# A change to a kernel

A Trainium2 kernel in raw Bass. Each change is traced through the code before it is run; then its result is given, and at the end why.

## The inputs

The reference program's inputs, by name, type and shape:

~~~text
x: float32 [16, 256, 256]
ctx_1024: float32 [16, 120, 256]
mask_Bx1xSxS2_ik1: int32 [16, 1, 256, 120]
L0_attn_pos_emb: float32 [2048, 256]
L0_attn_global_memory: float32 [1, 64, 256]
L0_attn_conv_w: float32 [256, 256, 4]
L0_attn_conv_b: float32 [256]
L0_attn_gate_w: float32 [512, 256]
L0_attn_gate_b: float32 [256]
L0_attn_out_w: float32 [256, 256]
L0_attn_out_b: float32 [256]
L0_xattn_Wq: float32 [256, 256]
L0_xattn_Wk: float32 [256, 256]
L0_xattn_Wv: float32 [256, 256]
L0_xattn_Wo: float32 [256, 256]
L0_ffn_router_w: float32 [8, 256]
L0_ffn_w1: float32 [8, 512, 256]
L0_ffn_w2: float32 [8, 256, 512]
L0_ffn_w3: float32 [8, 512, 256]
~~~

## The kernel

This version passes the check below. Parts that the changes do not touch are left out, as marked.

~~~python
from contextlib import ExitStack
import numpy as np
import concourse.bass as bass
from concourse import mybir
F32 = mybir.dt.float32
BF16 = mybir.dt.bfloat16
I32 = mybir.dt.int32
U32 = mybir.dt.uint32
ALU = mybir.AluOpType
ACT = mybir.ActivationFunctionType
AX_X = mybir.AxisListType.X
P = 128
D = 256
DT = D // P
H = 16
HD = D // H
HU = H // DT
NB = 16
S = 256
# ... lines 20 to 23 left out
KX = 120
# ... lines 25 to 33 left out
SCALE = 1.0 / float(np.sqrt(HD))
Q_PARTS = (0, 0, 0, 1, 1, 2)
K_PARTS = (0, 1, 2, 0, 1, 0)
SLOTS = len(Q_PARTS)
KS = SLOTS * HD
class Memory:
    def __init__(self, nc, a, ctx):
        self.nc, self.a, self.ctx = nc, a, ctx
        self.xres = self.sb("xres", [P, TILES, D])
        self.ident = self.sb("ident", [P, P])
        self.neg_ident = self.sb("neg_ident", [P, P], BF16)
        self.eps = self.sb("eps", [P, 4])
        self.scores = [self.ps(f"ps_scores{i}", [P, HU, P]) for i in range(2)]
        self.turn = self.ps("ps_turn", [P, HU, P])
        self.half = [self.turn[:, 4 * g:4 * g + 4, :] for g in range(2)]
        self.out = self.ps("ps_out", [P, 4, P])
        self.misc = self.ps("ps_misc", [P, 512])
    def sb(self, name, shape, dt=F32, ctx=None):
        return (ctx or self.ctx).enter_context(self.nc.sbuf_tensor(name, shape, dt))
    def ps(self, name, shape):
        return self.ctx.enter_context(self.nc.psum_tensor(name, shape, F32))
    def sem(self, name):
        return self.ctx.enter_context(self.nc.semaphore(name))
def build(nc, a):
    with ExitStack() as ctx:
        m = Memory(nc, a, ctx)
        with ExitStack() as c:
            self_attention(m, c)
        m.w1s = m.sb("w1s", [P, E * DT, HID])
        m.w3s = m.sb("w3s", [P, E * DT, HID])
        m.w2s = m.sb("w2s", [P, E * HT, D])
        with ExitStack() as c:
            cross_attention(m, c)
        with ExitStack() as c:
            experts(m, c)
def self_attention(m, ctx):
    nc, a = m.nc, m.a
    sb = lambda n, s, dt=F32: m.sb(n, s, dt, ctx)
    sem = lambda n: m.sem("sa_" + n)
    UPR = 2 * DT * NT
    OPR = UPR // 2
    R = 2
    NP = NB // R
    GK = 3 * G
    pos = sb("pos", [P, NT, D])
    conv_w = sb("conv_w", [P, DT, CK, D])
    conv_b = sb("conv_b", [P, D])
    gate_w = sb("gate_w", [P, 2 * DT, D])
    gate_b = sb("gate_b", [P, DT])
    out_w = sb("out_w", [P, DT, D])
    out_b = sb("out_b", [P, D])
    memory = sb("memory", [P, D])
    w = [sb(f"w{i}", [P, NT, D]) for i in range(4)]
    wT = sb("wT", [P, DT, R, S])
    wp = sb("wp", [P, 3, DT, R, S], BF16)
    rest = sb("rest", [P, DT, S])
    gn = sb("gn", [P, D])
    gT = sb("gT", [P, DT, GK])
    gp = sb("gp", [P, 3, DT, GK], BF16)
    grest = sb("grest", [P, DT, GK])
    qs = [sb(f"qs{i}", [KS, H, R, S], BF16) for i in range(2)]
    ks = [sb(f"ks{i}", [KS, H, R, S], BF16) for i in range(2)]
    gs = [sb(f"gs{i}", [KS, H, GK], BF16) for i in range(2)]
    vl = [sb(f"vl{i}", [P, NT, H, 2 * HD]) for i in range(2)]
    vg = [sb(f"vg{i}", [P, H, 2 * HD]) for i in range(2)]
    stats = [sb(f"stats{i}", [P, NT, 6]) for i in range(2)]
    mv = [sb(f"mv{i}", [P, NT, 2]) for i in range(2)]
    rstd = [sb(f"rstd{i}", [P, NT, 1]) for i in range(2)]
    rec = [sb(f"rec{i}", [P, H, 1]) for i in range(2)]
    att = [[sb(f"att{n}{kind}", [P, D]) for kind in range(2)] for n in range(NT)]
    attT = sb("attT", [P, 2 * DT, S])
    tanhT = sb("tanhT", [P, DT, S])
    diffT = sb("diffT", [P, DT, S])
    mixT = sb("mixT", [P, DT, S])
    probs = [sb(f"sa_probs{i}", [P, HU, P]) for i in range(2)]
    rowmax = [sb(f"sa_rowmax{i}", [P, HU], BF16) for i in range(2)]
    outT = [sb(f"sa_outT{i}", [P, 4, P]) for i in range(2)]
    w_scr = [nc.dram_tensor(f"w_scr{i}", [3, D, R * S], BF16, kind="Internal").ap() for i in range(2)]
    g_scr = [nc.dram_tensor(f"g_scr{i}", [3, D, GK], BF16, kind="Internal").ap() for i in range(2)]
    x_first, first_in, const_in = sem("x_first"), sem("first_in"), sem("const_in")
    x_in = [sem("x_in0"), sem("x_in1")]
    pool_set, dve_set, bias_set = sem("pool_set"), sem("dve_set"), sem("bias_set")
    stats_done, mv_done, rstd_done, norm_done, w_done = (
        sem(n) for n in ("stats_done", "mv_done", "rstd_done", "norm_done", "w_done"))
    wT_made, wT_read, w_first, w_split = (sem(n) for n in ("wT_made", "wT_read", "w_first", "w_split"))
    row0_stored, row0_stacked, w_stored, w_stacked = (
        sem(n) for n in ("row0_stored", "row0_stacked", "w_stored", "w_stacked"))
    vl_done, xb_done, vg_done = sem("vl_done"), sem("xb_done"), sem("vg_done")
    mem_made, mem_read, conv_made, conv_read, gT_made, gT_read = (
        sem(n) for n in ("mem_made", "mem_read", "conv_made", "conv_read", "gT_made", "gT_read"))
    g_first, g_split, g_stored, g_stacked = (sem(n) for n in ("g_first", "g_split", "g_stored", "g_stacked"))
    scored, maxed, shifted, exped, valued, out_copied = (
        sem(n) for n in ("scored", "maxed", "shifted", "exped", "valued", "out_copied"))
    back_made, rec_done, back_read, att_made, att_read = (
        sem(n) for n in ("back_made", "rec_done", "back_read", "att_made", "att_read"))
    gate_made, diff_done, tanh_done, half_done, mixed, proj_made, proj_read = (
        sem(n) for n in ("gate_made", "diff_done", "tanh_done", "half_done", "mixed", "proj_made", "proj_read"))
    N_FIRST, N_CONST = 2 * 16, 9 * 16
    side = [m.half[i].rearrange("p a b -> p (a b)") for i in range(2)]
    def unit(s):
        return s // 4, s // 2 % 2, s % 2
    def sync_program(sp):
        x_t = a["x"].rearrange("b (n p) d -> p (b n) d", p=P)
        def load_x(p):
            t = R * NT * p
# ... lines 139 to 155 stand in the diff
            sp.wait_ge(w_stacked, 192 * p)
            sp.dma_start(w_scr[i].rearrange("c (k p) t -> p c k t", p=P), wp[:].rearrange("p c k r t -> p c k (r t)"))\
                .then_inc(w_stored, 16)
# ... lines 159 to 166 stand in the diff
            if p > 0:
                sp.wait_ge(g_stacked, 96 * p)
            sp.dma_start(g_scr[i].rearrange("c (k p) t -> p c k t", p=P), gp[:]).then_inc(g_stored, 16)
# ... lines 170 to 176 stand in the diff
        sp.dma_start(m.xres[:, NT:2 * NT, :], x_t[:, NT:2 * NT, :]).then_inc(x_in[0], 16)
        load_x(1)
        stack_first_pair(0, row0_stored, row0_stacked)
        stack_first_pair(1, w_stored, w_stacked)
        stack_g(0)
        for p in range(1, NP):
            if p < NP - 1:
                load_x(p + 1)
            stack_w(p)
            stack_g(p)
    def gpsimd_program(pool):
        def deviations(c):
            i = c % 2
            pool.wait_ge(mv_done, NT * c + NT)
            if c > 1:
                pool.wait_ge(norm_done, NT * (c - 1))
            pool.tensor_scalar(rstd[i][:], mv[i][:, :, 1:2], EPS, None, ALU.add).then_inc(rstd_done, 1)
            pool.wait_ge(rstd_done, 2 * c + 1)
            pool.tensor_tensor(rstd[i][:], rstd[i][:], m.eps[:, 0:1].unsqueeze(1).broadcast_to((P, NT, 1)),
                               ALU.pow).then_inc(rstd_done, 1)
        def add_pos(c):
            pool.wait_ge(norm_done, NT * c + NT)
            pool.tensor_tensor(w[c % 4][:], w[c % 4][:], pos[:], ALU.add).then_inc(w_done, 1)
        def add_out_bias(c):
            x = m.xres[:, NT * c:NT * c + NT, :]
            pool.wait_ge(norm_done, NT * c + NT)
            pool.tensor_tensor(x, x, out_b[:].unsqueeze(1).broadcast_to((P, NT, D)), ALU.add).then_inc(xb_done, 1)
        def split_w(c):
            r = c % R
            pool.wait_ge(w_first, c + 1)
            if c > 0:
                pool.wait_ge(w_split, 3 * c)
            pool.tensor_tensor(rest[:], wT[:, :, r, :], wp[:, 0, :, r, :], ALU.subtract).then_inc(w_split, 1)
            pool.wait_ge(w_split, 3 * c + 1)
            pool.tensor_copy(wp[:, 1, :, r, :], rest[:]).then_inc(w_split, 1)
            pool.wait_ge(w_split, 3 * c + 2)
            pool.tensor_tensor(wp[:, 2, :, r, :], rest[:], wp[:, 1, :, r, :], ALU.subtract).then_inc(w_split, 1)
        def values_of(c):
            i, g = c % 2, slice(0, G) if c % R == 0 else slice(G, P)
            pool.wait_ge(w_done, c + 1)
            if c > 1:
                pool.wait_ge(valued, UPR * (c - 1))
            pool.tensor_copy(vl[i][:, :, :, 0:HD], w[c % 4][:].rearrange("p n (h d) -> p n h d", d=HD))\
                .then_inc(vl_done, 1)
            pool.wait_ge(conv_read, c // R + 1)
            pool.wait_ge(vl_done, c + 1)
            pool.tensor_copy(vg[i][g, :, 0:HD], gn[g, :].rearrange("p (h d) -> p h d", d=HD)).then_inc(vg_done, 1)
            pool.wait_ge(vg_done, c + 1)
        def split_g(p):
            pool.wait_ge(g_first, p + 1)
            pool.tensor_tensor(grest[:], gT[:], gp[:, 0, :, :], ALU.subtract).then_inc(g_split, 1)
            pool.wait_ge(g_split, 3 * p + 1)
            pool.tensor_copy(gp[:, 1, :, :], grest[:]).then_inc(g_split, 1)
            pool.wait_ge(g_split, 3 * p + 2)
            pool.tensor_tensor(gp[:, 2, :, :], grest[:], gp[:, 1, :, :], ALU.subtract).then_inc(g_split, 1)
        def difference(b):
            pool.wait_ge(att_read, NT * b + NT)
            if b > 0:
                pool.wait_ge(half_done, b)
            pool.tensor_tensor(diffT[:], attT[:, 0:DT, :], attT[:, DT:2 * DT, :], ALU.subtract).then_inc(diff_done, 1)
        pool.memset(m.eps[:, 0:1], -0.5).then_inc(pool_set, 1)
        pool.wait_ge(pool_set, 1)
        deviations(0)
        for i in range(2):
            pool.memset(vl[i][:], 1.0).then_inc(pool_set, 1)
            pool.memset(vg[i][:], 1.0).then_inc(pool_set, 1)
        pool.wait_ge(first_in, N_FIRST)
        pool.wait_ge(pool_set, 5)
        add_pos(0)
        deviations(1)
        add_pos(1)
        split_w(0)
        pool.wait_ge(const_in, N_CONST)
        pool.tensor_scalar(gate_b[:], gate_b[:], 0.5, None, ALU.mult).then_inc(bias_set, 1)
        split_w(1)
        pool.wait_ge(w_split, 6)
        pool.tensor_copy(vg[0][G:P, :, 0:HD], memory[G:P, :].rearrange("p (h d) -> p h d", d=HD)).then_inc(pool_set, 1)
        pool.wait_ge(pool_set, 6)
        pool.tensor_copy(vg[1][0:G, :, 0:HD], memory[0:G, :].rearrange("p (h d) -> p h d", d=HD)).then_inc(pool_set, 1)
        pool.wait_ge(pool_set, 7)
        split_g(0)
        values_of(0)
        deviations(2)
        add_pos(2)
        for c in range(3):
            add_out_bias(c)
        for b in range(NB + 1):
            ahead, nxt, even = b + 3 < NB, b // R + 1 < NP, b % R == 0
            if ahead:
                deviations(b + 3)
                add_pos(b + 3)
            if b + 1 < NB:
                values_of(b + 1)
            if nxt and even:
                split_w(b + 2)
            elif nxt:
                split_g(b // R + 1)
            if b > 0:
                difference(b - 1)
            if nxt and even:
                split_w(b + 3)
            if ahead:
                add_out_bias(b + 3)
    def tensor_program(pe):
        def turn_w(c, bank):
            pe.wait_ge(w_done, c + 1)
            for k in range(DT):
                for n in range(NT):
                    mm = pe.transpose(bank[:, k * S + n * P:k * S + (n + 1) * P], w[c % 4][:, n, k * P:(k + 1) * P],
                                      m.ident[:])
            mm.then_inc(wT_made, 1)
        def compress(p):
            taps = [(k, t) for k in range(DT) for t in range(CK)]
            pe.wait_ge(wT_read, R * p + R)
            for n, (k, t) in enumerate(taps):
                mm = pe.matmul(m.misc[:, 0:D], wT[:, k, :, :].rearrange("p r (g t) -> p t (r g)", t=CK)[:, t, :],
                               conv_w[:, k, t, :], start=(n == 0), stop=(n == len(taps) - 1))
            mm.then_inc(conv_made, 1)
        def turn_g(p):
            pe.wait_ge(conv_read, p + 1)
            for k in range(DT):
                mm = pe.transpose(m.misc[:, k * P:(k + 1) * P], gn[:, k * P:(k + 1) * P], m.ident[:])
            mm.then_inc(gT_made, 1)
        def scores(b, s):
            n, kind, f = unit(s)
            p, r, U = b // R, b % R, UPR * b + s
            i = p % 2
            ps = m.scores[s % 2]
            keys = (lambda h: gs[i][:, f * HU + h, r * G:r * G + P]) if kind else \
                (lambda h: ks[i][:, f * HU + h, r, n * P:(n + 1) * P])
            queries = lambda h: qs[i][:, f * HU + h, r, n * P:(n + 1) * P]
            if s == 0 and b == 0:
                pe.wait_ge(row0_stacked, 192)
            elif s == 0:
                pe.wait_ge(w_stacked, 192 * p + 192)
            if s == 2:
                pe.wait_ge(g_stacked, 96 * p + 96)
            if U > 1:
                pe.wait_ge(exped, U - 1)
            for h in range(HU):
                mm = pe.matmul(ps[:, h, :], keys(h), queries(h), start=(h % 4 == 0), stop=False,
                               skip_group_check=True)
            if kind:
                pe.wait_ge(maxed, U)
                for h in range(HU):
                    mm = pe.matmul(m.turn[:, h, :], queries(h), keys(h), start=(h % 4 == 0), stop=(h % 4 == 3),
                                   skip_group_check=True)
            mm.then_inc(scored, 1)
        def subtract_max(b, s):
            pe.wait_ge(maxed, UPR * b + s + 1)
            for h in range(HU):
                mm = pe.matmul(m.scores[s % 2][:, h, :], rowmax[s % 2][:, h:h + 1].broadcast_to((P, P)),
                               m.neg_ident[:], start=False, stop=(h % 4 == 3), skip_group_check=True)
            mm.then_inc(shifted, 1)
        def values(b, s):
            n, kind, f = unit(s)
            i, U = b % 2, UPR * b + s
            if s == 0:
                pe.wait_ge(vl_done, b + 1)
                pe.wait_ge(vg_done, b + 1)
            if f == 0 and U > 0:
                pe.wait_ge(out_copied, U // 2)
            pe.wait_ge(exped, U + 1)
            for h in range(HU):
                v = vg[i][:, f * HU + h, :] if kind else vl[i][:, n, f * HU + h, :]
                j = h % 4
                mm = pe.matmul(m.out[32 * j:32 * j + 32, 2 * f + h // 4, :], v, probs[s % 2][:, h, :], start=True,
                               stop=True, tile_position=(0, 32 * j), skip_group_check=True)
            mm.then_inc(valued, 1)
        def turn_back(b, n, kind, bank):
            o = OPR * b + 2 * n + kind
            pe.wait_ge(out_copied, o + 1)
            for g in range(4):
                mm = pe.transpose(bank[:, g * P:(g + 1) * P], outT[kind][:, g, :], m.ident[:])
            mm.then_inc(back_made, 1)
        def turn_att(b, n, bank):
            pe.wait_ge(back_read, OPR * b + 2 * n + 2)
            for kind in range(2):
                for k in range(DT):
                    c = (kind * DT + k) * P
                    mm = pe.transpose(bank[:, c:c + P], att[n][kind][:, k * P:(k + 1) * P], m.ident[:])
            mm.then_inc(att_made, 1)
        def gate(b):
            pe.wait_ge(att_read, NT * b + NT)
            for o in range(DT):
                for c in range(2 * DT):
                    mm = pe.matmul(m.misc[:, o * S:(o + 1) * S], gate_w[:, c, o * P:(o + 1) * P], attT[:, c, :],
                                   start=(c == 0), stop=(c == 2 * DT - 1))
            mm.then_inc(gate_made, 1)
        def project(b):
            pe.wait_ge(mixed, b + 1)
            for n in range(NT):
                for k in range(DT):
                    mm = pe.matmul(m.misc[:, n * D:(n + 1) * D], mixT[:, k, n * P:(n + 1) * P], out_w[:, k, :],
                                   start=(k == 0), stop=(k == DT - 1))
            mm.then_inc(proj_made, 1)
        pe.wait_ge(first_in, N_FIRST)
        turn_w(0, m.misc)
        turn_w(1, side[1])
        pe.wait_ge(const_in, N_CONST)
        for k in range(DT):
            mm = pe.transpose(side[0][:, k * G:(k + 1) * G], memory[0:G, k * P:(k + 1) * P], m.ident[0:G, 0:G])
        mm.then_inc(mem_made, 1)
        compress(0)
        turn_g(0)
        pe.wait_ge(dve_set, 1)
        scores(0, 0)
        for b in range(NB + 1):
            p = b // R
            some, more, old, even, nxt = b < NB, b < NB - 1, b > 0, b % R == 0, b // R + 1 < NP
            if some:
                subtract_max(b, 0)
                scores(b, 1)
            if old:
                turn_back(b - 1, 1, 0, side[1])
                values(b - 1, UPR - 1)
            if some:
                subtract_max(b, 1)
                if old:
                    pe.wait_ge(att_read, NT * (b - 1) + 1)
# ... lines 397 to 474 left out
    def scalar_program(act):
# ... lines 476 to 481 left out
        def first_w(c):
            p = c // R
            act.wait_ge(wT_read, c + 1)
            if p > 0:
                act.wait_ge(w_stored, 16 * p)
            if p == 1:
                act.wait_ge(row0_stored, 16)
            act.copy(wp[:, 0, :, c % R, :], wT[:, :, c % R, :]).then_inc(w_first, 1)
        def copy_gT(p):
            act.wait_ge(gT_made, p + 1)
            if p > 0:
                act.wait_ge(g_split, 3 * p)
# ... lines 494 to 496 left out
            if p > 0:
                act.wait_ge(g_stored, 16 * p)
            act.copy(gp[:, 0, :, :], gT[:]).then_inc(g_first, 1)
# ... lines 500 to 580 left out
    def vector_program(dve):
# ... lines 582 to 614 left out
        def divide(b, n, kind, bank):
# ... lines 616 to 620 left out
            dve.reciprocal(rec[kind][:], sums[:, :, HD:HD + 1]).then_inc(rec_done, 1)
# ... lines 622 to 624 left out
            dve.tensor_tensor(att[n][kind][:].rearrange("p (h d) -> p h d", d=HD), sums[:, :, 0:HD],
                              rec[kind][:].broadcast_to((P, H, HD)), ALU.mult).then_inc(back_read, 1)
# ... lines 627 to 648 left out
        add_conv_bias(0)
        apply_norm(2)
        maxima(0, 0)
        for b in range(NB + 1):
            some, more, old, even = b < NB, b < NB - 1, b > 0, b % R == 0
            ahead, nxt = b + 3 < NB, b // R + 1 < NP
            if some:
                maxima(b, 1)
            if old:
                divide(b - 1, 1, 0, side[1])
            if ahead:
                normalise(b + 3)
            if some:
                maxima(b, 2)
            if ahead:
                apply_norm(b + 3)
            if some:
                maxima(b, 3)
            if old:
                divide(b - 1, 1, 1, m.misc[:])
            if some:
                maxima(b, 4)
            if some:
                maxima(b, 5)
                divide(b, 0, 0, side[0])
            if some:
                maxima(b, 6)
            if old:
                mix_row(b - 1)
            if nxt and even:
                add_conv_bias(b // R + 1)
            if some:
                maxima(b, 7)
                divide(b, 0, 1, m.misc[:])
            if more:
                maxima(b + 1, 0)
            if old:
                residual(b - 1)
    with nc.Block() as block:
        block.sync(sync_program)
        block.gpsimd(gpsimd_program)
        block.tensor(tensor_program)
        block.scalar(scalar_program)
        block.vector(vector_program)
def cross_attention(m, ctx):
    nc, a = m.nc, m.a
    sb = lambda n, s, dt=F32: m.sb(n, s, dt, ctx)
    sem = lambda n: m.sem("xa_" + n)
    UPR = DT * NT
    wq, wk, wv, wo = (sb(n + "_sb", [P, DT, D]) for n in ("WqT", "WkT", "WvT", "WoT"))
    masked_score = sb("masked_score", [P, 1])
    xn = sb("xn", [P, NT, D])
    nT = sb("nT", [P, DT, S])
    ctx_n = [sb(f"ctx_n{i}", [KX, D]) for i in range(2)]
    cT = [sb(f"cT{i}", [P, DT, KX]) for i in range(2)]
    qT = sb("qT", [P, DT, S])
    qp = sb("qp", [P, 3, DT, S], BF16)
    kT = sb("kT", [P, DT, KX])
    kp = sb("kp", [P, 3, DT, KX], BF16)
    rest = sb("xrest", [P, DT, S])
    qs = [sb(f"xqs{i}", [KS, H, S], BF16) for i in range(2)]
    ks = [sb(f"xks{i}", [KS, H, KX], BF16) for i in range(2)]
    vx = [sb(f"vx{i}", [KX, H, 2 * HD]) for i in range(2)]
    mask = [sb(f"mask{i}", [P, NT, KX], I32) for i in range(2)]
    zero = [sb(f"zero{i}", [P, NT, KX], I32) for i in range(2)]
    stats = sb("xstats", [P, NT, 6])
    mv = sb("xmv", [P, NT, 2])
    rstd = sb("xrstd", [P, NT, 1])
    rec = sb("xrec", [P, H, 1])
    att = sb("xatt", [P, D])
    attT = sb("xattT", [P, DT, P])
    probs = [sb(f"xa_probs{i}", [P, HU, P]) for i in range(2)]
    probsT = [sb(f"xa_probsT{i}", [P, HU, P]) for i in range(2)]
    rowmax = [sb(f"xa_rowmax{i}", [P, HU], BF16) for i in range(2)]
    outT = [sb(f"xa_outT{i}", [P, 4, P]) for i in range(2)]
    q_scr = [nc.dram_tensor(f"q_scr{i}", [3, D, S], BF16, kind="Internal").ap() for i in range(2)]
    k_scr = [nc.dram_tensor(f"k_scr{i}", [3, D, KX], BF16, kind="Internal").ap() for i in range(2)]
    const_in, pool_set, row_in = sem("const_in"), sem("pool_set"), sem("row_in")
    stats_done, mv_done, rstd_done, norm_done, zero_done = (
        sem(n) for n in ("stats_done", "mv_done", "rstd_done", "norm_done", "zero_done"))
    nT_made, nT_read, cT_made, cT_read, q_made, q_read, k_made, k_read, v_made, v_read = (
        sem(n) for n in ("nT_made", "nT_read", "cT_made", "cT_read", "q_made", "q_read", "k_made", "k_read",
                         "v_made", "v_read"))
    q_first, q_split, q_stored, k_first, k_split, k_stored, stacked = (
        sem(n) for n in ("q_first", "q_split", "q_stored", "k_first", "k_split", "k_stored", "stacked"))
    scored, masked, maxed, shifted, exped, turned, valued, out_copied = (
        sem(n) for n in ("scored", "masked", "maxed", "shifted", "exped", "turned", "valued", "out_copied"))
    half_read = [sem("half0_read"), sem("half1_read")]
    back_made, rec_done, back_read, att_made, att_read, proj_made, proj_read = (
        sem(n) for n in ("back_made", "rec_done", "back_read", "att_made", "att_read", "proj_made", "proj_read"))
    N_CONST = 4 * 16
    def sync_program(sp):
        ctx_t = a["ctx"].rearrange("b k d -> k b d")
        mask_t = a["mask"].rearrange("b (n p) k -> p (b n) k", p=P)
        w1_t = a["w1T"].rearrange("e (k p) h -> p (e k) h", p=P)
        w3_t = a["w3T"].rearrange("e (k p) h -> p (e k) h", p=P)
        w2_t = a["w2T"].rearrange("e (k p) d -> p (e k) d", p=P)
        def load(b):
            i = b % 2
            if b > 0:
                sp.wait_ge(row_in, 80 * b)
            if b > 1:
                sp.wait_ge(cT_made, b - 1)
                sp.wait_ge(zero_done, b - 1)
            sp.dma_start(ctx_n[i][:].unsqueeze(1), ctx_t[:, b:b + 1, :]).then_inc(row_in, 16)
            sp.dma_start(mask[i][:], mask_t[:, NT * b:NT * b + NT, :]).then_inc(row_in, 16)
# ... lines 755 to 764 stand in the diff
            if b > 0:
                sp.wait_ge(stacked, 192 * b)
            sp.dma_start(q_scr[i].rearrange("c (k p) t -> p c k t", p=P), qp[:]).then_inc(q_stored, 16)
            sp.wait_ge(k_split, 3 * b + 3)
            sp.dma_start(k_scr[i].rearrange("c (k p) t -> p c k t", p=P), kp[:]).then_inc(k_stored, 16)
# ... lines 770 to 778 stand in the diff
        load(1)
        stack_row(0)
        load(2)
        stack_row(1)
        for b in range(NB - 2):
            if b < NB - 3:
                load(b + 3)
            stack_row(b + 2)
    def gpsimd_program(pool):
        def deviations(b):
            pool.wait_ge(mv_done, NT * b + NT)
            if b > 0:
                pool.wait_ge(norm_done, NT * b)
            pool.tensor_scalar(rstd[:], mv[:, :, 1:2], EPS, None, ALU.add).then_inc(rstd_done, 1)
            pool.wait_ge(rstd_done, 2 * b + 1)
            pool.tensor_tensor(rstd[:], rstd[:], m.eps[:, 0:1].unsqueeze(1).broadcast_to((P, NT, 1)),
                               ALU.pow).then_inc(rstd_done, 1)
        def make_zero(b):
            pool.wait_ge(row_in, 80 * b + 80)
            if b > 1:
                pool.wait_ge(masked, UPR * (b - 1))
            pool.tensor_scalar(zero[b % 2][:], mask[b % 2][:], 0.0, None, ALU.is_equal).then_inc(zero_done, 1)
        def split_row(b):
            pool.wait_ge(q_first, b + 1)
            if b > 0:
                pool.wait_ge(k_split, 3 * b)
            pool.tensor_tensor(rest[:], qT[:], qp[:, 0, :, :], ALU.subtract).then_inc(q_split, 1)
            pool.wait_ge(q_split, 3 * b + 1)
            pool.tensor_copy(qp[:, 1, :, :], rest[:]).then_inc(q_split, 1)
            pool.wait_ge(q_split, 3 * b + 2)
            pool.tensor_tensor(qp[:, 2, :, :], rest[:], qp[:, 1, :, :], ALU.subtract).then_inc(q_split, 1)
            pool.wait_ge(k_first, b + 1)
            pool.wait_ge(q_split, 3 * b + 3)
            pool.tensor_tensor(rest[:, :, 0:KX], kT[:], kp[:, 0, :, :], ALU.subtract).then_inc(k_split, 1)
            pool.wait_ge(k_split, 3 * b + 1)
            pool.tensor_copy(kp[:, 1, :, :], rest[:, :, 0:KX]).then_inc(k_split, 1)
            pool.wait_ge(k_split, 3 * b + 2)
            pool.tensor_tensor(kp[:, 2, :, :], rest[:, :, 0:KX], kp[:, 1, :, :], ALU.subtract).then_inc(k_split, 1)
        pool.memset(masked_score[:], 1e-9 / SCALE).then_inc(pool_set, 1)
        for i in range(2):
            pool.memset(vx[i][:], 1.0).then_inc(pool_set, 1)
        pool.wait_ge(pool_set, 3)
        deviations(0)
        deviations(1)
        split_row(0)
        make_zero(0)
        deviations(2)
        split_row(1)
        make_zero(1)
        for b in range(NB - 2):
            if b < NB - 3:
                deviations(b + 3)
            split_row(b + 2)
            make_zero(b + 2)
    def tensor_program(pe):
        def features(weights, xT, n):
            for o in range(DT):
                for k in range(DT):
                    mm = pe.matmul(m.misc[:, o * n:(o + 1) * n], weights[:, k, o * P:(o + 1) * P], xT[:, k, :],
                                   start=(k == 0), stop=(k == DT - 1))
            return mm
        def turn_n(b):
            pe.wait_ge(norm_done, NT * b + NT)
            for k in range(DT):
                for n in range(NT):
                    mm = pe.transpose(m.misc[:, k * S + n * P:k * S + (n + 1) * P], xn[:, n, k * P:(k + 1) * P],
                                      m.ident[:])
            mm.then_inc(nT_made, 1)
        def turn_c(b):
            pe.wait_ge(row_in, 80 * b + 80)
            for k in range(DT):
                mm = pe.transpose(m.misc[:, k * KX:(k + 1) * KX], ctx_n[b % 2][:, k * P:(k + 1) * P],
                                  m.ident[0:KX, 0:KX])
            mm.then_inc(cT_made, 1)
        def queries(b):
            pe.wait_ge(nT_read, b + 1)
            features(wq, nT, S).then_inc(q_made, 1)
        def keys(b):
            pe.wait_ge(cT_read, b + 1)
            features(wk, cT[b % 2], KX).then_inc(k_made, 1)
        def make_values(b):
            pe.wait_ge(cT_read, b + 1)
            for k in range(DT):
                mm = pe.matmul(m.misc[0:KX, 0:D], cT[b % 2][:, k, :], wv[:, k, :], start=(k == 0),
                               stop=(k == DT - 1))
            mm.then_inc(v_made, 1)
        def scores(b, s):
            n, f = s // DT, s % DT
            i, U = b % 2, UPR * b + s
            if s == 0:
                pe.wait_ge(stacked, 192 * b + 192)
            if U > 1:
                pe.wait_ge(exped, U - 1)
            for h in range(HU):
                mm = pe.matmul(m.scores[s % 2][:, h, 0:KX], qs[i][:, f * HU + h, n * P:(n + 1) * P],
                               ks[i][:, f * HU + h, :], start=(h % 4 == 0), stop=False, skip_group_check=True)
            mm.then_inc(scored, 1)
        def subtract_max(b, s):
            pe.wait_ge(maxed, UPR * b + s + 1)
            for g in range(2):
                mm = pe.matmul(m.scores[s % 2][:, 4 * g:4 * g + 4, 0:KX], m.neg_ident[:],
                               rowmax[s % 2][:, 4 * g:4 * g + 4].unsqueeze(2).broadcast_to((P, 4, KX)),
                               start=False, stop=True, skip_group_check=True)
            mm.then_inc(shifted, 1)
        def turn(b, s):
            U = UPR * b + s
            pe.wait_ge(exped, U + 1)
            for g in range(2):
                if U > 0:
                    pe.wait_ge(half_read[g], U)
                for h in range(4):
                    mm = pe.transpose(m.half[g][0:KX, h, :], probs[s % 2][:, 4 * g + h, 0:KX], m.ident[:])
                mm.then_inc(turned, 1)
        def values(b, s):
            f, U = s % DT, UPR * b + s
            if s == 0:
                pe.wait_ge(v_read, b + 1)
            pe.wait_ge(half_read[0], U + 1)
            pe.wait_ge(half_read[1], U + 1)
            if f == 0 and U > 0:
                pe.wait_ge(out_copied, U // 2)
            for h in range(HU):
                j = h % 4
                mm = pe.matmul(m.out[32 * j:32 * j + 32, 2 * f + h // 4, :], vx[b % 2][:, f * HU + h, :],
                               probsT[s % 2][0:KX, h, :], start=True, stop=True, tile_position=(0, 32 * j),
                               skip_group_check=True)
            mm.then_inc(valued, 1)
        def turn_back(b, n):
            pe.wait_ge(out_copied, NT * b + n + 1)
            for g in range(4):
                mm = pe.transpose(m.misc[:, g * P:(g + 1) * P], outT[n][:, g, :], m.ident[:])
            mm.then_inc(back_made, 1)
        def turn_att(b, n):
            pe.wait_ge(back_read, NT * b + n + 1)
            for k in range(DT):
                mm = pe.transpose(m.misc[:, k * P:(k + 1) * P], att[:, k * P:(k + 1) * P], m.ident[:])
            mm.then_inc(att_made, 1)
        def project(b, n):
            pe.wait_ge(att_read, NT * b + n + 1)
            for k in range(DT):
                mm = pe.matmul(m.misc[:, 0:D], attT[:, k, :], wo[:, k, :], start=(k == 0), stop=(k == DT - 1))
            mm.then_inc(proj_made, 1)
        pe.wait_ge(const_in, N_CONST)
        pe.wait_ge(pool_set, 3)
        turn_n(0)
        pe.wait_ge(nT_read, 1)
        turn_c(0)
        pe.wait_ge(cT_read, 1)
        queries(0)
        pe.wait_ge(q_read, 1)
        keys(0)
        pe.wait_ge(k_read, 1)
        make_values(0)
        pe.wait_ge(v_read, 1)
        turn_n(1)
        pe.wait_ge(nT_read, 2)
        turn_c(1)
        pe.wait_ge(cT_read, 2)
        queries(1)
        pe.wait_ge(q_read, 2)
        keys(1)
        scores(0, 0)
        for b in range(NB + 1):
            some, more, ahead, old = b < NB, b < NB - 1, b < NB - 2, b > 0
            if some:
                scores(b, 1)
            if old:
                if b > 1:
                    pe.wait_ge(proj_read, NT * (b - 1))
                else:
                    pe.wait_ge(v_read, 2)
                turn_back(b - 1, 0)
            if some:
                subtract_max(b, 0)
# ... lines 953 to 1022 left out
    def scalar_program(act):
# ... lines 1024 to 1029 left out
        def copy_q(b):
            act.wait_ge(q_made, b + 1)
            if b > 0:
                act.wait_ge(q_split, 3 * b)
            act.copy(qT[:], m.misc[:].rearrange("p (k t) -> p k t", k=DT)).then_inc(q_read, 1)
        def first_q(b):
            act.wait_ge(q_read, b + 1)
            if b > 0:
                act.wait_ge(q_stored, 16 * b)
            act.copy(qp[:, 0, :, :], qT[:]).then_inc(q_first, 1)
        def copy_k(b):
            act.wait_ge(k_made, b + 1)
            if b > 0:
                act.wait_ge(k_split, 3 * b)
            act.copy(kT[:], m.misc[:, 0:DT * KX].rearrange("p (k t) -> p k t", k=DT)).then_inc(k_read, 1)
            act.wait_ge(k_read, b + 1)
            if b > 0:
                act.wait_ge(k_stored, 16 * b)
            act.copy(kp[:, 0, :, :], kT[:]).then_inc(k_first, 1)
        def copy_v(b):
# ... lines 1050 to 1052 left out
            act.copy(vx[b % 2][:, :, 0:HD], m.misc[0:KX, 0:D].rearrange("p (h d) -> p h d", d=HD))\
# ... lines 1054 to 1123 left out
    def vector_program(dve):
# ... lines 1125 to 1153 left out
        def divide(b, n):
# ... lines 1155 to 1157 left out
            dve.reciprocal(rec[:], sums[:, :, HD:HD + 1]).then_inc(rec_done, 1)
# ... lines 1159 to 1161 left out
            dve.tensor_tensor(att[:].rearrange("p (h d) -> p h d", d=HD), sums[:, :, 0:HD],
                              rec[:].broadcast_to((P, H, HD)), ALU.mult).then_inc(back_read, 1)
# ... lines 1164 to 1210 left out
def experts(m, ctx):
# ... lines 1212 to 1221 left out
    out_stored = m.sem("out_stored")
# ... lines 1223 to 1229 left out
def route(m, ctx, xn_dram, sum_dram, slot_row, slot_share, tile_expert):
    nc, a = m.nc, m.a
    sb = lambda n, s, dt=F32: m.sb(n, s, dt, ctx)
    sem = lambda n: m.sem("rt_" + n)
# ... lines 1234 to 1236 left out
    before = sb("before_sb", [P, P])
# ... lines 1238 to 1268 left out
    const_in, pool_set = sem("const_in"), sem("pool_set")
    stats_done, mv_done, rstd_done, norm_done = (
        sem(n) for n in ("stats_done", "mv_done", "rstd_done", "norm_done"))
    stored = [sem("stored0"), sem("stored1")]
    sums_stored = sem("sums_stored")
    nT_made, nT_read, logits_made = sem("nT_made"), sem("nT_read"), sem("logits_made")
    shifted, exped, stepped, selected, counted = (
        sem(n) for n in ("shifted", "exped", "stepped", "selected", "counted"))
    hot_done, shares_done, placed = sem("hot_done"), sem("shares_done"), sem("placed")
# ... lines 1278 to 1289 left out
    def sync_program(sp):
# ... lines 1291 to 1294 left out
        sp.dma_start(before[:], a["before"]).then_inc(const_in, 16)
# ... lines 1296 to 1332 left out
    def tensor_program(pe):
# ... lines 1334 to 1356 left out
        pe.matmul(prefix_ps, before[:], flat(sel), start=True, stop=True)
# ... lines 1358 to 1488 left out
def expert_tiles(m, ctx, xn_dram, sum_dram, slot_row, slot_share, tile_expert):
    nc = m.nc
    sb = lambda n, s, dt=F32: m.sb(n, s, dt, ctx)
    sem = lambda n: m.sem("et_" + n)
# ... lines 1493 to 1504 left out
    from_done, x_in, x_turned, xT_read, h_made, silu_done, gate_done = (
        sem(n) for n in ("from_done", "x_in", "x_turned", "xT_read", "h_made", "silu_done", "gate_done"))
    gate_turned, gT_read, y_made, y_scaled, to_done, share_done, y_added = (
        sem(n) for n in ("gate_turned", "gT_read", "y_made", "y_scaled", "to_done", "share_done", "y_added"))
# ... lines 1509 to 1634 left out
def layout(x, ctx_1024, mask_Bx1xSxS2_ik1, L0_attn_pos_emb, L0_attn_global_memory, L0_attn_conv_w,
# ... lines 1636 to 1639 left out
    return {
# ... lines 1641 to 1650 left out
        "ident": np.eye(P, dtype=np.float32), "before": np.triu(np.ones((P, P), np.float32), 1),
# ... lines 1652 to 1665 left out
~~~

## The check

Each version is built for the chip and then run in the instruction-level simulator with its race detector on. The run must end, and the outputs must be finite and agree with the reference within bounds. A version can fail by a data race, a semaphore race, a deadlock, NaN or inf, wrong values, a read of memory that it has not written, or a refusal by the build. The simulator fills memory that was never written with NaN and refuses most reads of bytes that still belong to an earlier tile.

## Change 1, to the kernel above

~~~diff
--- before.py
+++ after.py
@@ -139,17 +139,18 @@
             if p > 1:
                 sp.wait_ge(x_in[p % 2], 16 * (p // 2))
             sp.dma_start(m.xres[:, t:t + R * NT, :], x_t[:, t:t + R * NT, :]).then_inc(x_in[p % 2], 16)
-        def stack(dst, scratch, parts, loaded):
+        def stack(dst, scratch, parts, loaded, before):
             for s, part in enumerate(parts):
-                sp.dma_start(dst[s * HD:(s + 1) * HD], scratch[part].rearrange("(h d) t -> d h t", d=HD))\
-                    .then_inc(loaded, 16)
+                if s > 2:
+                    sp.wait_ge(loaded, before + 16 * (s - 2))
+                sp.dma_start(dst[s:KS:SLOTS], scratch[part].rearrange("(h d) t -> d h t", d=HD)).then_inc(loaded, 16)
         def stack_first_pair(r, stored, stacked):
             rows = w_scr[0][:, :, r * S:(r + 1) * S]
             sp.wait_ge(w_split, 3 * r + 3)
             sp.dma_start(rows.rearrange("c (k p) t -> p c k t", p=P), wp[:, :, :, r, :]).then_inc(stored, 16)
             sp.wait_ge(stored, 16)
-            stack(qs[0][:, :, r, :], rows, Q_PARTS, stacked)
-            stack(ks[0][:, :, r, :], rows, K_PARTS, stacked)
+            stack(qs[0][:, :, r, :], rows, Q_PARTS, stacked, 0)
+            stack(ks[0][:, :, r, :], rows, K_PARTS, stacked, 96)
         def stack_w(p):
             i = p % 2
             sp.wait_ge(w_split, 3 * R * (p + 1))
@@ -159,8 +160,8 @@
             sp.wait_ge(w_stored, 16 * p + 16)
             if p > 1:
                 sp.wait_ge(scored, R * UPR * (p - 1))
-            stack(qs[i][:].rearrange("k h r t -> k h (r t)"), w_scr[i], Q_PARTS, w_stacked)
-            stack(ks[i][:].rearrange("k h r t -> k h (r t)"), w_scr[i], K_PARTS, w_stacked)
+            stack(qs[i][:].rearrange("k h r t -> k h (r t)"), w_scr[i], Q_PARTS, w_stacked, 192 * p)
+            stack(ks[i][:].rearrange("k h r t -> k h (r t)"), w_scr[i], K_PARTS, w_stacked, 192 * p + 96)
         def stack_g(p):
             i = p % 2
             sp.wait_ge(g_split, 3 * p + 3)
@@ -170,7 +171,7 @@
             sp.wait_ge(g_stored, 16 * p + 16)
             if p > 1:
                 sp.wait_ge(scored, R * UPR * (p - 1))
-            stack(gs[i][:], g_scr[i], K_PARTS, g_stacked)
+            stack(gs[i][:], g_scr[i], K_PARTS, g_stacked, 96 * p)
         sp.dma_start(m.xres[:, 0:NT, :], x_t[:, 0:NT, :]).then_inc(x_first, 16)
         sp.dma_start(m.ident[:], a["ident"]).then_inc(first_in, 16)
         sp.dma_start(pos[:], a["pos_emb"][0:S].rearrange("(n p) d -> p n d", p=P)).then_inc(first_in, 16)
@@ -755,10 +756,11 @@
             sp.dma_start(m.w1s[:, b:b + 1, :], w1_t[:, b:b + 1, :]).then_inc(row_in, 16)
             sp.dma_start(m.w3s[:, b:b + 1, :], w3_t[:, b:b + 1, :]).then_inc(row_in, 16)
             sp.dma_start(m.w2s[:, 2 * b:2 * b + 2, :], w2_t[:, 2 * b:2 * b + 2, :]).then_inc(row_in, 16)
-        def stack(dst, scratch, parts):
+        def stack(dst, scratch, parts, before):
             for s, part in enumerate(parts):
-                sp.dma_start(dst[s * HD:(s + 1) * HD, :, :],
-                             scratch[part].rearrange("(h d) t -> d h t", d=HD)).then_inc(stacked, 16)
+                if s > 2:
+                    sp.wait_ge(stacked, before + 16 * (s - 2))
+                sp.dma_start(dst[s:KS:SLOTS], scratch[part].rearrange("(h d) t -> d h t", d=HD)).then_inc(stacked, 16)
         def stack_row(b):
             i = b % 2
             sp.wait_ge(q_split, 3 * b + 3)
@@ -770,9 +772,9 @@
             if b > 1:
                 sp.wait_ge(scored, UPR * (b - 1))
             sp.wait_ge(q_stored, 16 * b + 16)
-            stack(qs[i], q_scr[i], Q_PARTS)
+            stack(qs[i], q_scr[i], Q_PARTS, 192 * b)
             sp.wait_ge(k_stored, 16 * b + 16)
-            stack(ks[i], k_scr[i], K_PARTS)
+            stack(ks[i], k_scr[i], K_PARTS, 192 * b + 96)
         for w, name in ((wq, "WqT"), (wk, "WkT"), (wv, "WvT"), (wo, "WoT")):
             sp.dma_start(w[:], a[name].rearrange("(k p) o -> p k o", p=P)).then_inc(const_in, 16)
         load(0)
~~~

### Trace

1. The diff, hunk by hunk.
 - Self `stack`: gains `before`. The destination goes from `dst[s * HD:(s + 1) * HD]` to `dst[s:KS:SLOTS]`, and a wait on `loaded` is added for s > 2.
 - `stack_first_pair`: passes 0 for qs and 96 for ks, on `row0_stacked` (r=0) or `w_stacked` (r=1).
 - `stack_w`: passes 192p and 192p+96 on `w_stacked`.
 - `stack_g`: passes 96p on `g_stacked`.
 - Cross `stack`: the same slice and wait on `stacked`.
 - `stack_row`: passes 192b and 192b+96.
 - Buffers touched are qs, ks, gs in both phases. No PSUM, tags or sizes change.

2. Does the strided slice cover the tile? HD = 256/16 = 16, SLOTS = 6, KS = 96. For s=0 the slice 0:96:6 names partitions 0, 6, ..., 90, which is 16. For s=5 it names 5, 11, ..., 95, again 16. The six sets are disjoint and cover 0..95, so nothing is left unwritten and nothing overlaps. The source `scratch[part].rearrange("(h d) t -> d h t", d=HD)` is [16, 16, t], which matches the destination shape.

3. Is a step of six partitions legal here? These are DMAs, not compute operands, and the step sits in dim 0. The Trainium skill's DMA rules warn about later dims that step whole partitions, because the partition comes from dim 0 only. Here the later dims are h and t, inside one row. For self qs, `rearrange("k h r t -> k h (r t)")` merges contiguous r and t, as before. The matmuls still read `qs[i][:, ...]` over all 96 partitions with step one, so the engine-side operands are unchanged.

4. Does the permutation break the scores? The old row for slot s, element d was 16s+d; the new row is 6d+s. qs uses Q_PARTS, ks and gs use K_PARTS, and all go through the changed `stack`. On row 6d+s the query holds part Q_PARTS[s] and the key part K_PARTS[s], for the same d. The contraction sums the same 96 products in another order. At most fp32 rounding moves. Values stay right.

5. Do the bases match the counters? `row0_stacked` starts at 0. qs brings it to 96, and ks with base 96 brings it to 192. `w_stacked` sees its first twelve DMAs in `stack_first_pair(1, ...)`, bases 0 and 96, ending at 192. `stack_w(1)` uses 192 and 288, ending at 384, and the last, p=7, uses 1344 and 1440, ending at 1536. `g_stacked` uses 0, 96, ..., 672. Cross uses 192b and 192b+96, at b=15 2880 and 2976, ending at 3072. All agree with the consumers' `192 * p + 192`, `96 * p + 96` and `192 * b + 192`.

6. Can an added wait hang sp? In the first list at s=3 the wait is base+16 while 48 has been issued. At s=4 it is base+32 with 64 issued, and at s=5 base+48 with 80 issued. In the ks list at s=3 it is 96+16 with 144 issued. Each target lies below what sp has already issued on that semaphore, and those DMAs wait for nothing else. No deadlock arises.

7. Which increments meet the wait at s=3 of the first qs list? `row0_stacked` is 0, and DMAs s=0, 1, 2 are issued with no wait between them, each adding 16. Then `sp.wait_ge(loaded, before + 16 * (s - 2))` asks for 16. Its intent is that DMA 0 has landed. DMA 1 or 2 could complete first and supply the 16, or a mix of partial increments from all three could. The Trainium skill's DMA page states that completion is not FIFO per issuing engine, and that two DMAs in flight on one semaphore let a wait pass on the later one's increments. Issue order on sp therefore closes nothing.

8. Do later trips narrow it? At s=4 the target is 32 while four DMAs totalling 64 may be outstanding or landed in any combination. At s=5 it is 48 out of 80. In the ks list at s=3, the target is 112 of 144 issued. The last three qs DMAs can still be in flight beside ks 0..2, so up to six candidates exist. The same holds in `stack_w(1)` (target 208 of 240), in `stack_g(0)` (16 of 48) and in cross `stack_row(0)`.

9. Does any line elsewhere fix the order of these increments? `sp.wait_ge(stored, 16)` runs before the list and orders only the scratch store. The block-start waits `w_stacked, 192 * p` and `g_stacked, 96 * p` require every issued increment, so they are unambiguous, but they stand outside the list. By contrast, `load_x` keeps two loads in flight on two semaphores, `x_in[p % 2]`, where each wait covers everything issued on its own semaphore. `row_in` is waited at 80b before more are issued. The added waits are the printed ones where less than the issued total on a shared DMA semaphore is requested.

10. Does memory depend on the ambiguous wait? The next DMA writes disjoint partitions and reads scratch already stored, so no data race follows. Consumers wait for the full 192 or 96. For slot reuse, `scored, R * UPR * (p - 1)` still precedes the list in `stack_w` and `stack_g`, and `scored, UPR * (b - 1)` still precedes it in `stack_row`. The wait works only as a throttle and would leave values correct. The check, however, counts a wait that different increments can meet as a failure by itself.

11. Weighing. The strided layout is consistent on both sides, and the bases and totals are sound. The fault is the partial wait on one semaphore with three or more DMAs outstanding, first met in `stack_first_pair(0, ...)` at s=3 on `row0_stacked` >= 16. It is there on every schedule, since nothing separates DMAs 0, 1 and 2. The remaining doubt is whether the detector objects to such a wait when no memory access relies on it. The forecast is a semaphore race.

Verdict before the run: it fails with a semaphore race (chance of passing: 12 in 100).

### Result

The version failed with a semaphore race.

~~~text
SemaphoreRace: SP (I-64) waits for semaphore $118 sa_row0_stacked >= 16, which can be met by SP (I-60) (incremented it to 16) and also by SP (I-62) (incremented it to 48): on hardware the wait may pass after either.
~~~

## Trying a fix

Step 7 found it: SP's wait sa_row0_stacked >= 16 is its s = 3 wait, while three DMAs that add 48 are in flight. I-60 takes the count to 16 and I-62 to 48, so either meets it. The wait must cover all issued increments, in cross-attention's stack too.

~~~diff
--- before.py
+++ after.py
@@ -142,6 +142,6 @@
         def stack(dst, scratch, parts, loaded, before):
             for s, part in enumerate(parts):
-                if s > 2:
-                    sp.wait_ge(loaded, before + 16 * (s - 2))
+                if s == 3:
+                    sp.wait_ge(loaded, before + 16 * s)
                 sp.dma_start(dst[s:KS:SLOTS], scratch[part].rearrange("(h d) t -> d h t", d=HD)).then_inc(loaded, 16)
         def stack_first_pair(r, stored, stacked):
@@ -759,6 +759,6 @@
         def stack(dst, scratch, parts, before):
             for s, part in enumerate(parts):
-                if s > 2:
-                    sp.wait_ge(stacked, before + 16 * (s - 2))
+                if s == 3:
+                    sp.wait_ge(stacked, before + 16 * s)
                 sp.dma_start(dst[s:KS:SLOTS], scratch[part].rearrange("(h d) t -> d h t", d=HD)).then_inc(stacked, 16)
         def stack_row(b):
~~~

At s = 3 exactly before + 48 has been issued on the semaphore, so the wait needs every increment, and later ones are ordered after it. Three DMAs of a list at most still fly together, the strided slices stay, and no semaphore is added. Totals of 96 and 192 are unchanged, and no target exceeds what was issued, so no deadlock follows. What remains is a fault in the strided layout that the first stop hid; both sides permute alike, so that seems unlikely. Chance of passing: 88 in 100.

The patched version passed the check.

The pass confirms the cause and that `dst[s:KS:SLOTS]` stands in both phases; it was not run on a chip. The patch cures the fault for the check. It gives up the sliding window: s = 3 waits for all three DMAs, s = 4 and s = 5 for none. At most three of a list are in flight, but up to six across the boundary from qs to ks. No run tested either hunk alone.

## Why change 1 failed

The rule for a `>=` wait on DMAs in flight is that an increment which the wait does not count must be ordered after the wait or after the increments that the wait counts. The Trainium skill's DMA page gives the ground: HWDGE completion is not FIFO per issuing engine, and two DMAs in flight on one semaphore can fill each other's count. Before the change nothing waited inside a list; on the semaphores of the lists sp waited only for full totals.

By the code a chip's values would not be harmed (not run): the DMAs write disjoint partitions from scratch already waited for, and consumers and scratch reuse wait for every increment.

On a chip. Only the checker objects to this; by the code and the pages no harm to the result on a chip follows (not run).

The trace in hindsight. The forecast was right, and by the right cause. Step 7 decided it, with the site, semaphore and value that the message gives; step 9 rightly separated the full-total waits from the partial ones.

Step 8 is false in "up to six candidates". Its target of 112 out of 144 is right, but single increments count: nine DMAs are issued by then, and nine with 15 each make 135, so all nine can still be in flight when the wait passes. Six holds only if DMAs complete whole. Step 1 is loose in "qs, ks, gs in both phases": only self-attention has gs, and cross-attention stacks qs and ks alone; the forecast does not rest on it. The last sentence of step 9 is too wide: in cross-attention `turn_c(0)` waits for `row_in` at 80, and sp may by then have issued `load(1)`, which brings the issued total to 160. That wait is safe because sp waits for the same 80 before it issues those DMAs, so they are ordered after the increments counted.

The result settles step 11's doubt: the detector objects though no memory access relies on the wait. The patched version's pass supports steps 2 to 4, since it keeps the strided slice and the order of the parts.

To carry over. When a change throttles DMAs by waiting for part of what is in flight on one semaphore, compare each target with the total already issued on it. If it is smaller, and nothing orders the DMAs beyond the target after the increments that it counts, one of them can help to meet it. Then wait for the whole issued total, or give each DMA in flight its own semaphore.
